# A change to a kernel

A Trainium2 kernel in raw Bass. Each change is traced through the code before it is run; then its result is given, and at the end why.

## The inputs

From the reference program:

~~~python
kernel_name = 'mk_decoder_postln_d2_seqx_r8_69ca25'
~~~

The reference program's inputs, by name, type and shape:

~~~text
x: float32 [4, 256, 256]
ctx_512: float32 [4, 256, 64]
L0_attn_w_q: float32 [256, 2048]
L0_attn_b_q: float32 [2048]
L0_attn_w_k: float32 [256, 2048]
L0_attn_b_k: float32 [2048]
L0_attn_w_v: float32 [256, 2048]
L0_attn_b_v: float32 [2048]
L0_attn_w_o: float32 [2048, 256]
L0_attn_b_o: float32 [256]
L0_xattn_Wq: float32 [64, 64]
L0_xattn_Wk: float32 [64, 64]
L0_xattn_gamma_raw: float32 []
L0_ffn_weight: float32 [256, 256]
L0_ffn_scale: float32 [256]
L0_ffn_expert_masks: float32 [32, 256, 256]
L0_ffn_router_w: float32 [32, 256]
L1_attn_Wq: float32 [256, 2048]
L1_attn_Wk: float32 [256, 512]
L1_attn_Wv: float32 [256, 512]
L1_attn_Wo: float32 [2048, 256]
L1_attn_head_scale: float32 [1, 16, 1, 1]
L1_xattn_W_k: float32 [64, 64]
L1_xattn_b_k: float32 [64]
L1_xattn_ln_gamma: float32 [256]
L1_xattn_ln_beta: float32 [256]
L1_ffn_w_router: float32 [256, 16]
L1_ffn_we1: float32 [16, 256, 128]
L1_ffn_we3: float32 [16, 256, 128]
L1_ffn_we2: float32 [16, 128, 256]
L1_ffn_ws1: float32 [256, 512]
L1_ffn_ws3: float32 [256, 512]
L1_ffn_ws2: float32 [512, 256]
~~~

## The kernel

This version passes the check below. Parts that the changes do not touch are left out, as marked.

~~~python
import concourse.bass as bass
from concourse import mybir
from contextlib import ExitStack
F32 = mybir.dt.float32
F32R = mybir.dt.float32r
BF16 = mybir.dt.bfloat16
ALU = mybir.AluOpType
ACT = mybir.ActivationFunctionType
AX = mybir.AxisListType
P = 128
B, T, D = 4, 256, 256
NT = B * T // P
KC = D // P
NTOK = B * T
HALF = NTOK // 2
BANK = 512
HEADS, DH = 16, 128
GROUP = 4
GROUPS = HEADS // GROUP
PASS_STEPS, STEPS = HEADS // 2, GROUP // 2
PAIRS_OF_HEADS = 2 * PASS_STEPS
# ... lines 22 to 29 left out
HALF_TILES = (range(0, NT // 2), range(NT // 2, NT))
# ... lines 31 to 50 left out
def decoder(nc, a, out):
    with ExitStack() as ctx:
# ... lines 53 to 55 left out
        def sem(name):
            if name.startswith("su_"):
                c.finished.append(nc.alloc_semaphore(name))
# ... lines 59 to 61 left out
        sb = lambda name, shape, dt=F32: ctx.enter_context(nc.sbuf_tensor(name, shape, dt))
        c.banks = [ctx.enter_context(nc.psum_tensor(f"bank{i}", [P, BANK], F32)) for i in range(8)]
# ... lines 64 to 90 left out
        c.raw = {n: sb(f"raw_{n}", [DH, GROUP, D] if n == "o" else [P, KC, GROUP * DH]) for n in "qkvo"}
        c.spare = sb("spare", [P, 4, 2 * BANK])
# ... lines 93 to 108 left out
        last = nc.tensor.matmul(out, l, r, start=start, stop=not start)
# ... lines 110 to 114 left out
def setup(c, weights):
    nc, a = c.nc, c.a
    with ExitStack() as ctx:
        sb = lambda name, shape, dt=F32: ctx.enter_context(nc.sbuf_tensor(name, shape, dt))
# ... lines 119 to 135 left out
        with nc.Block() as block:
            @block.sync
            def _(sp):
# ... lines 139 to 146 left out
                for i, n in enumerate(("b_q", "b_k", "b_v")):
                    sp.dma_start(bias_nat[i * HEADS:(i + 1) * HEADS], a[f"L0_attn_{n}"].rearrange("(h d) -> h d", d=DH)).then_inc(s_w, 16)
# ... lines 149 to 157 left out
            def _(pe):
# ... lines 159 to 194 left out
                for b in range(B):
                    for h in range(2):
                        cols = slice(b * T + h * P, b * T + (h + 1) * P)
                        keys = slice(b * T, (b + 1) * T)
# ... lines 199 to 201 left out
            def _(act):
                hi = Count(s_hi)
# ... lines 204 to 239 left out
            def _(dve):
                lo = Count(s_lo)
# ... lines 242 to 294 left out
class AttentionWeights:
    def __init__(self, c, layer):
        self.c, self.layer, self.rope = c, layer, layer == 1
        names = [f"L0_attn_w_{n}" for n in "qkvo"] if not self.rope else [f"L1_attn_W{n}" for n in "qkvo"]
        self.dram = {n: c.a[name].rearrange("(k p) n -> p k n", p=P) for n, name in zip("qkv", names)}
        self.dram["o"] = c.a[names[3]].rearrange("(h d) n -> d h n", d=DH)
        self.KH = 1 if self.rope else GROUP
        self.width = {"q": GROUP * DH, "k": self.KH * DH, "v": GROUP * DH, "o": GROUP}
    def __enter__(self):
        self.memory = ExitStack()
        sb = lambda name, shape, dt=F32: self.memory.enter_context(self.c.nc.sbuf_tensor(f"a{self.layer}_{name}", shape, dt))
# ... lines 306 to 314 stand in the diff
            self.cos, self.sin, self.scale_row = sb("cos", [P, T]), sb("sin", [P, T]), sb("scale_row", [P, HEADS])
            self.s_table = S("table")
            self.norm3, self.gain, self.place = Norm(self.c, "norm3", sb), sb("gain", [P, NT]), sb("place", [P, NT], mybir.dt.uint32)
            self.got = [self.c.sim[:, t] if t < NT // 2 else self.c.kvt[:, (t - NT // 2) * D:(t - NT // 2 + 1) * D] for t in range(NT)]
            self.s_got = [S(f"got{t}") for t in range(NT)]
            self.s_norm3, self.s_turn, self.s_turn_hi = S("norm3"), S("turn"), S("turn_hi")
        return self
    def __exit__(self, *error):
# ... lines 323 to 330 stand in the diff
    def sums(self, dve, tiles):
        nc, c, norm = self.c.nc, self.c, self.norm3
        for t in tiles:
            dve.wait_ge(self.s_got[t], 16)
# ... lines 335 to 338 left out
            nc.vector.bn_stats(norm.stats[:, t], c.x[:, t])
        if tiles.stop in (NT // 2, NT):
            norm.aggregate(dve, tiles.stop // (NT // 2) - 1)
    def root(self, pool, half):
        nc, norm, part = self.c.nc, self.norm3, slice(HALF_TILES[half].start, HALF_TILES[half].stop)
        pool.wait_ge(norm.s_var, half + 1)
        n = self.own.inc(nc.gpsimd.tensor_scalar(norm.shifted[:, part], norm.mv[:, part, 1], EPS, None, ALU.add))
        pool.wait_ge(self.own.sem, n)
        nc.gpsimd.tensor_tensor(norm.rstd[:, part], norm.shifted[:, part], self.c.half_neg[:, part], ALU.pow).then_inc(norm.s_rstd, 1)
# ... lines 348 to 354 stand in the diff
        if self.rope:
            a = self.c.a
            sp.dma_start(self.cos[:], a["cos"]).then_inc(self.s_table, 16)
            sp.dma_start(self.sin[:], a["sin"]).then_inc(self.s_table, 16)
            sp.dma_start(self.scale_row[:], a["L1_attn_head_scale"].rearrange("a h b c -> (a h b c)").partition_broadcast(P)).then_inc(self.s_table, 16)
    def split(self, pool, parts, done):
        nc = self.c.nc
        for hi, lo, raw in parts:
            n = self.own.inc(nc.gpsimd.tensor_tensor(hi, raw, self.c.one[:].unsqueeze(1).broadcast_to(list(raw.shape)), ALU.mult))
        pool.wait_ge(self.own.sem, n)
        for hi, lo, raw in parts:
            last = nc.gpsimd.tensor_tensor(lo, raw, f32(hi), ALU.subtract)
        last.then_inc(done, 1)
# ... lines 368 to 378 stand in the diff
        self.split(pool, [(self.hi[n][:], self.lo[n][:], self.raw[n][:])], done)
    def first_splits(self, pool):
        for s in range(STEPS):
            self.split_proj(pool, s)
    def second_splits(self, pool):
        self.split_all(pool, "v", 0, self.s_split_v)
class Masks:
    PAIRS, RAW = EXPERTS0 // 2, 2
    def __init__(self, c):
# ... lines 388 to 390 left out
        self.raw = [as_pair(flat(c.kv[:])), as_pair(c.kvt[:])]
        homes = [flat(home).bitcast(BF16) for home in (c.spare[:], c.small[:], c.raw["v"][:], c.raw["o"][:], c.raw["q"][:])]
        size = 2 * KC * D
        self.masked = [as_pair(home[:, at:at + size]) for home in homes for at in range(0, home.shape[-1], size)]
        self.AFTER_VALUES, self.AFTER_KEPT = 10, 12
        self.s_raw = [c.sem(f"mask_raw{i}") for i in range(self.RAW)]
        self.s_spare, self.s_masked = c.sem("mask_spare"), c.sem("masked")
    def load(self, sp, pair):
        if pair == 0:
            sp.wait_ge(self.s_spare, 1)
        elif pair >= self.RAW:
            sp.wait_ge(self.s_masked, pair - self.RAW + 1)
        for e in range(2):
            sp.dma_start(self.raw[pair % self.RAW][:, e], self.c.a["L0_ffn_expert_masks"][2 * pair + e].rearrange("(k p) i -> p k i", p=P)).then_inc(self.s_raw[pair % self.RAW], 16)
    def mask(self, pool, pair):
        pool.wait_ge(self.s_raw[pair % self.RAW], (pair // self.RAW + 1) * 32)
        wide = self.c.tern[:].unsqueeze(1).broadcast_to([P, 2, KC, D])
        self.nc.gpsimd.tensor_tensor(self.masked[pair], self.raw[pair % self.RAW], wide, ALU.mult).then_inc(self.s_masked, 1)
# ... lines 409 to 439 stand in the diff
    rope = layer == 1
    KH, units = weights.KH, weights.units
    s_raw, s_split_proj, s_split_v, s_split_o = weights.s_raw, weights.s_split_proj, weights.s_split_v, weights.s_split_o
    LAST = PAIRS_OF_HEADS - 1
    LAST_GROUP = LAST // STEPS
    PROJ_BEFORE = [sum(len(units(i)) for i in range(s)) for s in range(PAIRS_OF_HEADS + 1)]
    RING = 3
    number = ring_units(units, rope)
    def ring_bank(step, s, u):
# ... lines 449 to 461 stand in the diff
        ot_hi, ot_lo = sb("ot_hi", [DH, GROUP, HALF], F32R), sb("ot_lo", [DH, GROUP, HALF], F32R)
        neg_peak = sb("neg_peak", [P, NT])
        row_sum, row_inv = sb("row_sum", [P, 2, NT]), sb("row_inv", [P, 2, NT])
        if rope:
            cos, sin, scale_row, s_table = weights.cos, weights.sin, weights.scale_row, weights.s_table
            along, across = (c.sim[:, 4 * i:4 * i + 4].rearrange("p (u t) n -> p u (t n)", u=2) for i in range(2))
        else:
            doubled = [weights.raw[n][:].rearrange("p k n -> p (k n)") for n in "qk"]
            similar = [c.sim[:, 4 * half:4 * half + 4].rearrange("p t n -> p (t n)") for half in range(2)]
            work = [sb(f"work{i}", [P, T]) for i in range(2)]
            top8 = sb("top8", [P, 8])
        S = lambda name: c.sem(f"a{layer}_{name}")
        s_proj, s_v, s_pv, s_o = S("proj"), S("v"), S("pv"), S("o")
        s_taken = S("taken")
        s_ot_hi = S("ot_hi")
        s_vals = S("vals")
        s_scores, s_peak, s_exp, s_inv, s_norm = S("scores"), S("peak"), S("exp"), S("inv"), S("norm")
        s_pt, s_pt_free = S("pt"), S("pt_free")
        if rope:
            s_turns, s_rope = S("turns"), S("rope")
        if not rope:
            s_tanh, s_kept, s_kept_t, s_residual = S("tanh"), S("kept"), S("kept_t"), S("residual")
        def rows_of(i):
            return (0, B) if i == 0 else (B + 2 * (i - 1), 2)
        def scores_bank(b, q):
            return (0, b * P, P) if q == 0 else (1 + b // 2, (b % 2) * T, T)
        def vals_of(s):
            return vals[s // PASS_STEPS] if rope else vals[0]
        def vals_cols(s, j):
            at = head_of(s, j) // GROUP if rope else head_of(s, j) % GROUP
            return slice(at * DH, (at + 1) * DH)
# ... lines 493 to 502 stand in the diff
                    if not rope and g == LAST_GROUP:
                        for pair in range(4, 6):
                            c.masks.load(sp, pair)
                    sp.wait_ge(s_split_o, g)
                    weights.load(sp, "o", g)
                    if not rope and g >= 5:
                        for pair in ((0, 1), (2, 3), range(6, c.masks.PAIRS))[g - 5]:
                            c.masks.load(sp, pair)
# ... lines 511 to 514 left out
            def _(pool):
                def split_proj(s):
                    if s >= STEPS:
                        pool.wait_ge(s_proj, PROJ_BEFORE[s - STEPS + 1])
# ... lines 519 to 522 left out
                    weights.split_all(pool, "v", g, s_split_v)
                def split_o(g):
                    if g:
                        pool.wait_ge(s_o, g * 2)
                    weights.split_all(pool, "o", g, s_split_o)
# ... lines 528 to 534 stand in the diff
                    pool.wait_ge(c.s_ffn_weight, 16)
                    nc.gpsimd.tensor_scalar(c.clipped[:], c.ffn_weight[:], 2.0, 1.0, ALU.mult, ALU.min)
                    pool.drain()
                    nc.gpsimd.tensor_scalar(c.ffn_weight[:], c.clipped[:], -1.0, 12582912.0, ALU.max, ALU.add)
# ... lines 539 to 543 left out
                MASKED_AT = {10: (0, 1), 12: (2, 3), 13: (4, 5), 14: range(6, c.masks.AFTER_KEPT), LAST: range(c.masks.AFTER_KEPT, c.masks.PAIRS)}
# ... lines 545 to 554 left out
                def split_keys(part):
# ... lines 556 to 560 left out
                    elif part == 1:
                        nc.gpsimd.tensor_tensor(batches(c.kvt), batches(c.kvt), c.kvt_mean[:].unsqueeze(2).broadcast_to([P, B, T]), ALU.add)
                        pool.drain()
                        nc.gpsimd.tensor_tensor(weighted.rearrange("p (b t) -> p b t", b=B), batches(c.kvt), c.rows[:, ROW_GAMMA].unsqueeze(1).broadcast_to([P, B, T]), ALU.mult)
                    elif part == 2:
# ... lines 566 to 568 left out
                    elif part == 3:
# ... lines 570 to 573 left out
                if rope:
                    rotate(0)
# ... lines 576 to 578 left out
                if rope:
                    rotate(1)
                    weights.gather(pool, 1)
                else:
# ... lines 583 to 594 stand in the diff
                        weights.root(pool, 1)
                    if not rope and s % STEPS and s // STEPS < 4:
                        split_keys(s // STEPS)
                    if not rope and s == 9:
# ... lines 599 to 602 left out
            def _(pe):
                def claim(step, s, u):
                    n = number[step, s, u]
                    if n >= RING:
                        pe.wait_ge(s_taken, n - RING + 1)
                    return ring_bank(step, s, u)
                def proj(s, part):
                    if not part:
                        return
                    pe.wait_ge(s_split_proj, s + 1)
                    if rope and s == PASS_STEPS:
# ... lines 614 to 619 stand in the diff
                        for k in range(KC):
                            last = mm3(nc, bank[:], hi[:, k, at:at + DH], lo[:, k, at:at + DH], c.xt_hi[:, k, tokens(s)], c.xt_lo[:, k, tokens(s)], k == 0, k == KC - 1)
                        last.then_inc(s_proj, 1)
                def values_tile(s, t, bank):
                    at = tokens(s).start + t * P
                    cols = slice(at, at + P)
                    for k in range(KC):
                        last = mm3(nc, bank[:], c.xt_hi[:, k, cols], c.xt_lo[:, k, cols], weights.hi["v"][:, k], weights.lo["v"][:, k], k == 0, k == KC - 1)
                    last.then_inc(s_v, 1)
                def values(g):
                    if not rope:
                        pe.wait_ge(s_split_v, g + 1)
                    for t in range(NT // 2):
                        values_tile(PASS_STEPS if rope else g * STEPS, t, claim("v", g, t))
                def first_values(tiles):
                    pe.wait_ge(s_split_v, 1)
                    for t in tiles:
# ... lines 637 to 645 stand in the diff
                        pe.wait_ge(s_exp, s * NT)
# ... lines 647 to 659 stand in the diff
                    for slot in range(4 * banks.start, 4 * banks.stop):
                        b, j = slot // 3, slot % 3
                        turned = 3 * s + slot // 4
                        if slot % 4 == 0 and turned >= 2:
                            pe.wait_ge(s_pt_free, turned - 1)
                        if slot % 6 == 0:
                            pe.wait_ge(s_norm, 3 * s + b // 2 + 2)
                        i, at, width = scores_bank(b, min(j, 1))
                        at += P if j == 2 else 0
                        last = nc.tensor.transpose(c.banks[3 + turned % 2][:, slot % 4 * P:(slot % 4 + 1) * P], probs[s % 2][:, i, at:at + P], c.ident[:])
                        if slot % 4 == 3:
                            last.then_inc(s_pt, 1)
                def pv(s):
                    if rope:
                        if s >= PASS_STEPS:
                            pe.wait_ge(s_taken, taken("v", 1, NT // 2 - 1))
                    else:
                        pe.wait_ge(s_taken, taken("v", s // STEPS, NT // 2 - 1))
                    for j in range(2):
                        bank = claim("pv", s, j)
                        for i in range(2):
                            b = 2 * j + i
                            pe.wait_ge(s_pt_free, 3 * s + (3 * b + 2) // 4 + 1)
                            at = 3 * b * P
                            cols = vals_cols(s, j)
                            out = bank[:, i * T:(i + 1) * T]
                            nc.tensor.matmul(out, vals_of(s)[:, 2 * i, cols], probs_t[:, at:at + T], start=True, stop=False)
                            last = nc.tensor.matmul(out[:, P:], vals_of(s)[:, 2 * i + 1, cols], probs_t[:, at + T:at + T + P], start=False, stop=True)
                        last.then_inc(s_pv, 1)
                def output(g):
                    pe.wait_ge(s_split_o, g + 1)
                    pe.wait_ge(s_taken, taken("pv", g * STEPS + 1, 1))
# ... lines 692 to 699 left out
                def last_output(heads):
                    pe.wait_ge(s_split_o, LAST_GROUP + 1)
                    pe.wait_ge(s_exp, PAIRS_OF_HEADS * NT)
                    pe.wait_ge(s_taken, taken("pv", LAST - 1 + (heads.stop - 1) // 2, (heads.stop - 1) % 2))
                    for u in range(2):
                        if 0 in heads:
                            nc.tensor.matmul(c.banks[u][:], c.ident_bf[:], c.zero[:].broadcast_to([P, BANK]), start=True, stop=False)
                        for i in range(2):
                            cols = slice((2 * u + i) * P, (2 * u + i + 1) * P)
                            for h in heads:
                                last = mm3(nc, c.banks[u][:, i * D:(i + 1) * D], ot_hi[:, h, cols], ot_lo[:, h, cols], weights.hi["o"][:, h], weights.lo["o"][:, h],
# ... lines 711 to 713 left out
                def turn():
                    pe.wait_ge(weights.s_norm3, NT)
                    for k in range(KC):
                        bank = claim("turn", 0, k)
# ... lines 718 to 720 left out
                def kept_transposes():
                    pe.wait_ge(s_kept, 1)
                    pe.wait_ge(s_pt_free, 3 * PAIRS_OF_HEADS)
                    pe.wait_ge(s_taken, taken("pv", LAST, 1))
                    for b in range(B):
                        for i in range(2):
                            for j in range(2):
                                last = nc.tensor.transpose(c.banks[4 + b][:, i * T + j * P:i * T + (j + 1) * P], c.sim[:, 2 * b + j, i * P:(i + 1) * P], c.ident[:])
# ... lines 729 to 760 stand in the diff
                        if not rope:
                            values(s // STEPS + 1)
                        output(s // STEPS)
                    if rope and s == TURN_STEP:
                        turn()
# ... lines 766 to 770 left out
            def _(act):
                def exps(s):
                    for q in range(2):
                        for b in range(B):
                            i, at, width = scores_bank(b, q)
                            if at == 0:
                                act.wait_ge(s_peak, 3 * s + i + 1)
                            n = q * B + b
                            nc.scalar.activation(probs[s % 2][:, i, at:at + width], c.banks[i][:, at:at + width], ACT.Exp, bias=neg_peak[:, n:n + 1], scale=-1.0,
# ... lines 780 to 784 left out
                def pv(s):
                    for j in range(2):
                        act.wait_ge(s_pv, 2 * s + j + 1)
                        dst, src = ot_hi[:, s % STEPS * 2 + j], ring_bank("pv", s, j)[:]
                        head = head_of(s, j)
                        if rope:
                            last = nc.scalar.activation(dst, src, ACT.Copy, scale=scale_row[:, head:head + 1])
                        else:
                            last = nc.scalar.activation(dst, src, ACT.Identity, bias=c.bias_t[:, 2 * HEADS + head:2 * HEADS + head + 1])
                        last.then_inc(s_ot_hi, 1)
                def norm(s):
                    for i in range(3):
                        act.wait_ge(s_inv, 3 * s + i + 1)
                        n, rows = rows_of(i)
                        width = BANK // rows
                        for r in range(rows):
                            part = probs[s % 2][:, i, r * width:(r + 1) * width]
                            last = nc.scalar.activation(part, part, ACT.Copy, scale=row_inv[:, s % 2, n + r:n + r + 1])
                        last.then_inc(s_norm, 1)
                def turn():
                    for k in range(KC):
                        act.wait_ge(weights.s_turn, k + 1)
                        nc.scalar.activation(c.xt_hi[:, k, HALF:], ring_bank("turn", 0, k)[:], ACT.Copy).then_inc(weights.s_turn_hi, 1)
                def tanhs():
                    act.wait_ge(s_split_proj, PAIRS_OF_HEADS)
                    for half in range(2):
                        nc.scalar.activation(doubled[half], similar[half], ACT.Tanh, scale=0.5).then_inc(s_tanh, 1)
                def first_values(tiles):
                    for t in tiles:
                        act.wait_ge(s_v, t + 1)
                        src = c.banks[3 + t % 2] if rope else ring_bank("v", 0, t)
                        nc.scalar.activation(vals[0][:, t], src[:], ACT.Copy).then_inc(s_vals, 1)
                if rope:
# ... lines 818 to 824 stand in the diff
                norm(0)
                for s in range(LAST + 1):
                    late = s == LAST - 1 or rope and s % STEPS
                    if s < LAST and not late:
                        exps(s + 1)
# ... lines 830 to 839 stand in the diff
                    if not rope and s == LAST - 2:
                        tanhs()
            @block.vector
            def _(dve):
                def proj(s, u):
                    n = PROJ_BEFORE[s] + u
                    what, j = units(s)[u]
                    bank = ring_bank("proj", s, u)
                    dve.wait_ge(s_proj, n + 1)
                    if rope:
                        two = lambda ap: ap.rearrange("p (b t) -> p b t", b=2)
                        many = lambda ap, size: ap.unsqueeze(1).broadcast_to([size, 2, T])
                        if n >= 2:
                            dve.wait_ge(s_rope, n - 1)
                        nc.vector.tensor_tensor(two(along[:, n % 2]), two(bank[:]), many(cos[:], P), ALU.mult)
                        for to, at in ((0, HALF_BLOCK), (HALF_BLOCK, 0)):
                            last = nc.vector.tensor_tensor(two(across[to:to + HALF_BLOCK, n % 2]), two(bank[at:at + HALF_BLOCK]),
                                                           many(sin[at:at + HALF_BLOCK], HALF_BLOCK), ALU.mult)
                        last.then_inc(s_taken, 1)
                    else:
                        head = head_of(s, j) + (0 if what == "q" else HEADS)
                        bias = c.bias_t[:, head:head + 1]
                        if what == "q":
                            last = nc.vector.tensor_scalar(queries[:, j], bank[:], bias, SCALE, ALU.add, ALU.mult)
                        else:
                            last = nc.vector.tensor_scalar(keys[:, j], bank[:], bias, None, ALU.add)
                        last.then_inc(s_taken, 1)
# ... lines 867 to 869 left out
                def peaks(s):
                    for i in range(3):
                        dve.wait_ge(s_scores, 3 * s + i + 1)
                        n, rows = rows_of(i)
                        width = BANK // rows
                        mask = c.causal[:, 2 - width // P:].rearrange("p m k -> p (m k)")
                        for r in range(rows):
                            part = c.banks[i][:, r * width:(r + 1) * width]
                            last = nc.vector.tensor_tensor_reduce(part, part, mask, -1.0, 3e38, ALU.add, ALU.min, neg_peak[:, n + r:n + r + 1])
                        last.then_inc(s_peak, 1)
                def inverses(s):
                    for i in range(3):
                        n, rows = rows_of(i)
                        dve.wait_ge(s_exp, s * NT + n + rows)
                        nc.vector.reciprocal(row_inv[:, s % 2, n:n + rows], row_sum[:, s % 2, n:n + rows]).then_inc(s_inv, 1)
                def pv(s):
                    for j in range(2):
                        dve.wait_ge(s_ot_hi, 2 * s + j + 1)
                        head = head_of(s, j)
                        if rope:
                            factor, op = scale_row[:, head:head + 1], ALU.mult
                        else:
                            factor, op = c.bias_t[:, 2 * HEADS + head:2 * HEADS + head + 1], ALU.add
                        at = s % STEPS * 2 + j
                        nc.vector.scalar_tensor_tensor(ot_lo[:, at], ring_bank("pv", s, j)[:], factor, f32(ot_hi[:, at]), op,
                                                       ALU.subtract).then_inc(s_taken, 1)
                def turn():
                    for k in range(KC):
                        dve.wait_ge(weights.s_turn_hi, k + 1)
                        nc.vector.tensor_tensor(c.xt_lo[:, k, HALF:], ring_bank("turn", 0, k)[:], f32(c.xt_hi[:, k, HALF:]), ALU.subtract).then_inc(s_taken, 1)
# ... lines 900 to 919 left out
                PART = 2 * ROUNDS // STEPS
                def keep(tiles):
# ... lines 922 to 925 left out
                    for t in tiles:
                        last = nc.vector.scalar_tensor_tensor(c.sim[:, t], c.sim[:, t], c.thr[:, t:t + 1], doubled[t // 4][:, t % 4 * T:(t % 4 + 1) * T],
# ... lines 928 to 934 left out
                if rope:
                    dve.wait_ge(s_table, 48)
                    dve.wait_ge(s_turns, 2)
                for u in range(len(units(0))):
# ... lines 939 to 944 stand in the diff
                    search, rest = len(units(1)), 2 * ROUNDS - len(units(1))
                    for u in range(NT // 2):
# ... lines 947 to 954 stand in the diff
                    count = len(units(s + 2)) if s + 2 <= LAST else 0
# ... lines 956 to 975 stand in the diff
                    if rope and s == PASS_STEPS - 2:
                        for u in range(NT // 2):
                            values(1, u)
                    if s % STEPS and s < LAST:
                        if not rope:
                            for u in range(NT // 2):
                                values(s // STEPS + 1, u)
                        for u in range(2):
                            output(s // STEPS, u, ring_bank("o", s // STEPS, u))
# ... lines 985 to 988 left out
                    if rope and s == TURN_STEP:
                        turn()
                if not rope:
                    symmetric()
                for u in range(2):
                    output(LAST_GROUP, u, c.banks[u])
class Norm:
    def __init__(self, c, name, sb, summed=False):
# ... lines 997 to 1012 left out
    def means(self, pool):
        for half in range(2):
            part = slice(HALF_TILES[half].start, HALF_TILES[half].stop)
            pool.wait_ge(self.s_sum, half + 1)
            self.nc.gpsimd.tensor_scalar(self.neg_mean[:, part], self.sums[:, part], -1.0 / D, None, ALU.mult).then_inc(self.s_mean, 1)
# ... lines 1018 to 1023 left out
    def root(self, pool, half, eps=EPS, factor=1.0, squares=None):
        part = slice(HALF_TILES[half].start, HALF_TILES[half].stop)
# ... lines 1026 to 1031 left out
        last = self.nc.gpsimd.tensor_tensor(self.rstd[:, part], self.shifted[:, part], self.c.half_neg[:, part], ALU.pow)
# ... lines 1033 to 1044 left out
class Transposed:
    def __init__(self, c, name, like=None, base=0):
        self.c, self.nc, self.base = c, c.nc, base
        self.s_tr, self.s_hi, self.s_lo = (like.s_tr, like.s_hi, like.s_lo) if like else (c.sem(f"{name}_{n}") for n in ("tr", "hi", "lo"))
# ... lines 1049 to 1055 left out
    def act(self, act, halves=range(2)):
        for n, h, k in self.order(halves):
            act.wait_ge(self.s_tr, self.base + n + 1)
            self.nc.scalar.activation(self.c.xt_hi[:, k, h * HALF:(h + 1) * HALF], self.c.banks[4 + n][:], ACT.Copy).then_inc(self.s_hi, 1)
# ... lines 1060 to 1064 left out
    def wait(self, pe, half=1):
# ... lines 1066 to 1068 left out
class Router:
    def __init__(self, c, name, sb, w, experts, raw_banks, out, flat=None):
        self.c, self.nc, self.w, self.experts, self.raw_banks, self.out = c, c.nc, w, experts, raw_banks, out
        self.flat = flat if flat is not None else sb(f"{name}_flat", [2 * experts, NTOK])[:]
        self.s_raw, self.s_flat, self.s_logits = (c.sem(f"{name}_{n}") for n in ("raw", "flat", "logits"))
# ... lines 1074 to 1076 left out
    def raw_pe(self, pe, turned):
        for half, bank in enumerate(self.raw_banks):
# ... lines 1079 to 1084 left out
            last.then_inc(self.s_raw, 1)
# ... lines 1086 to 1092 left out
    def act(self, act):
        for half, bank in enumerate(self.raw_banks):
            act.wait_ge(self.s_raw, half + 1)
            self.nc.scalar.activation(self.flat[:, half * HALF:(half + 1) * HALF], bank[0:2 * self.experts], ACT.Copy).then_inc(self.s_flat, 1)
SLOTS0 = 64
TILES0 = 47
CHUNK = BANK // SLOTS0
CHUNKS = -(-TILES0 // CHUNK)
def graph_and_masked_experts(c, weights):
# ... lines 1102 to 1105 left out
    with ExitStack() as ctx:
        sb = lambda name, shape, dt=F32: ctx.enter_context(nc.sbuf_tensor(f"b_{name}", shape, dt))
# ... lines 1108 to 1116 left out
        numbers, first = sb("numbers", [P, NT, EXPERTS0]), sb("first", [P, NT])
# ... lines 1118 to 1133 left out
        S = lambda name: c.sem(f"b_{name}")
# ... lines 1135 to 1150 left out
        with nc.Block() as block:
# ... lines 1152 to 1189 left out
            def _(pe):
                def turn(pair):
# ... lines 1192 to 1195 left out
                    for k in range(KC):
                        for e in range(2):
                            for o in range(KC):
                                at = k * 2 * D + e * D + o * P
# ... lines 1200 to 1217 left out
                def products(q):
# ... lines 1219 to 1222 left out
                    for j in range(first_tile, stop):
# ... lines 1224 to 1227 left out
                        at = chunk_cols(q).start + j % CHUNK * SLOTS0
# ... lines 1229 to 1261 left out
            def _(act):
# ... lines 1263 to 1271 left out
                def evict(m):
                    act.wait_ge(s_out, m + 1)
                    r, part = m // 2, m % 2 * BANK
                    if r >= STAGES:
                        act.wait_ge(s_stored[r % STAGES], 16 * (r // STAGES))
                    width = len(tiles_of(m)) * D
                    nc.scalar.activation(staged[r % STAGES][:, part:part + width], c.banks[m % YBANKS][0:SLOTS0, 0:width], ACT.Copy).then_inc(s_y, 1)
# ... lines 1279 to 1296 left out
            def _(dve):
# ... lines 1298 to 1333 left out
                nc.vector.tensor_tensor(chosen[:, 0:NT], found[:], wide(first), ALU.is_equal).then_inc(s_chosen, 1)
# ... lines 1335 to 1374 left out
def cross_and_experts(c):
# ... lines 1376 to 1380 left out
    with ExitStack() as ctx:
        sb = lambda name, shape, dt=F32: ctx.enter_context(nc.sbuf_tensor(f"d_{name}", shape, dt))
# ... lines 1383 to 1395 left out
        raw = [sb(f"raw{i}", [P, 3, D]) for i in range(2)]
        w_hi, w_lo = ([sb(f"w_{n}{i}", [P, 3, D], F32R) for i in range(2)] for n in ("hi", "lo"))
        silu, act_full = sb("silu", [P, 2, HALF]), [sb(f"h{i}", [HID, NTOK]) for i in range(2)]
        h_hi, h_lo = ([sb(f"h_{n}{i}", [HID, NTOK], F32R) for i in range(2)] for n in ("hi", "lo"))
        S = lambda name: c.sem(f"d_{name}")
# ... lines 1401 to 1410 left out
        with nc.Block() as block:
            @block.sync
            def _(sp):
                sp.dma_start(wr[:], a["L1_ffn_w_router"].rearrange("(k p) e -> p k e", p=P)).then_inc(s_wr, 16)
                def load(j, done, first, third, second):
                    sp.wait_ge(s_split_up, done)
                    sp.dma_start(raw[j][:, 0].rearrange("p (k n) -> p k n", k=KC), first).then_inc(s_raw_up[j], 16)
                    sp.dma_start(raw[j][:, 1].rearrange("p (k n) -> p k n", k=KC), third).then_inc(s_raw_up[j], 16)
                    sp.wait_ge(s_split_down, done)
                    sp.dma_start(raw[j][:, 2], second).then_inc(s_raw_down[j], 16)
# ... lines 1421 to 1433 left out
            def _(pool):
# ... lines 1435 to 1442 left out
                def split(j, part, done):
                    width = part.stop - part.start
                    n = own.inc(nc.gpsimd.tensor_tensor(w_hi[j][:, part], raw[j][:, part], c.one[:].unsqueeze(1).broadcast_to([P, width, D]), ALU.mult))
                    pool.wait_ge(s_pool, n)
                    nc.gpsimd.tensor_tensor(w_lo[j][:, part], raw[j][:, part], f32(w_hi[j][:, part]), ALU.subtract).then_inc(done, 1)
# ... lines 1448 to 1460 left out
                def turn(i, more):
# ... lines 1462 to 1481 left out
            def _(pe):
# ... lines 1483 to 1494 left out
                for half in range(2):
                    pe.wait_ge(s_ot_lo, half + 1)
                    for hi, lo, banks, s_done in ((c.kvt_hi, c.kvt_lo, SIM, s_sim), (c.kvg_hi, c.kvg_lo, WEIGHTED, s_weighted)):
                        for b in range(2 * half, 2 * half + 2):
                            keys = slice(b * T, (b + 1) * T)
# ... lines 1500 to 1541 left out
            def _(act):
# ... lines 1543 to 1545 left out
                for h in range(2):
                    act.wait_ge(s_ot, h + 1)
                    nc.scalar.activation(ot[:, h * HALF:(h + 1) * HALF], c.banks[h][:], ACT.Copy).then_inc(s_ot_hi, 1)
# ... lines 1549 to 1575 left out
            def _(dve):
# ... lines 1577 to 1590 left out
                for half in range(2):
                    part = slice(HALF_TILES[half].start, HALF_TILES[half].stop)
# ... lines 1593 to 1600 left out
                    nc.vector.tensor_scalar(peak[:, part], peak[:, part], -1.0, None, ALU.mult).then_inc(s_peak, 1)
                for half in range(2):
                    part = slice(HALF_TILES[half].start, HALF_TILES[half].stop)
# ... lines 1604 to 1647 left out
                def add(i, j, units=range(OUT), norm=None):
                    for u in units:
                        dve.wait_ge(s_out, i * (2 * OUT) + (2 * OUT + j * OUT + u + 1))
                        for t in range(2 * u, 2 * u + 2):
                            g = flat[:, bass.ds(i * 2 + (t * PIECES + j), 1)]
                            last = nc.vector.scalar_tensor_tensor(c.x[:, t], c.banks[4 + u][:, (t % 2) * D:(t % 2 + 1) * D], g, c.x[:, t], ALU.mult, ALU.add,
                                                                  accum_out=norm.sums[:, t:t + 1] if norm else None)
                        if not norm:
                            last.then_inc(s_used, 1)
                        elif u == units[-1]:
                            last.then_inc(norm.s_sum, 1)
# ... lines 1659 to 1703 left out
~~~

## The check

Each version is built for the chip and then run in the instruction-level simulator with its race detector on. The run must end, and the outputs must be finite and agree with the reference within bounds. A version can fail by a data race, a semaphore race, a deadlock, NaN or inf, wrong values, a read of memory that it has not written, or a refusal by the build. The simulator fills memory that was never written with NaN and refuses most reads of bytes that still belong to an earlier tile.

## Change 1, to the kernel above

~~~diff
--- before.py
+++ after.py
@@ -306,9 +306,11 @@
         S = lambda name: self.c.sem(f"a{self.layer}_{name}")
         shape = {n: [P, KC, self.width[n]] for n in "qkv"} | {"o": [DH, GROUP, D]}
         self.raw = {n: self.c.raw[n][:] if n == "o" else self.c.raw[n][:, :, 0:self.width[n]] for n in "qkvo"}
+        self.raw_odd = {n: self.c.spare[:, i, 0:KC * self.width[n]].rearrange("p (k n) -> p k n", k=KC) for i, n in enumerate("qk")}
         self.hi = {n: sb(f"w{n}_hi", shape[n], F32R) for n in "qkvo"}
         self.lo = {n: sb(f"w{n}_lo", shape[n], F32R) for n in "qkvo"}
         self.s_raw = {n: S(f"raw_{n}") for n in "qkvo"}
+        self.s_raw_odd = {n: S(f"raw_odd_{n}") for n in "qk" if self.rope}
         self.s_split_proj, self.s_split_v, self.s_split_o = S("split_proj"), S("split_v"), S("split_o")
         self.own = Count(S("pool"))
         if self.rope:
@@ -323,8 +325,15 @@
         self.memory.close()
     def units(self, s):
         if self.rope:
-            return [("k", 0), ("q", 0), ("q", 1)] if s % 2 == 0 else [("q", 0), ("q", 1)]
+            first, ahead = s % PASS_STEPS == 0, s % STEPS and (s + 1) % PASS_STEPS
+            return [("k", 0)] * first + [("q", 0), ("q", 1)] + [("k", 0)] * bool(ahead)
         return [("k", 0), ("k", 1), ("q", 0), ("q", 1)]
+    def raw_of(self, n, g):
+        return self.raw_odd[n] if self.rope and n in "qk" and g % 2 else self.raw[n]
+    def loaded(self, n, g):
+        if self.rope and n in "qk":
+            return (self.s_raw_odd if g % 2 else self.s_raw)[n], (g // 2 + 1) * 16
+        return self.s_raw[n], (g + 1) * 16
     def gather(self, pool, half):
         for t in HALF_TILES[half]:
             self.c.nc.gpsimd.indirect_dma_start(self.got[t], None, self.c.y_sorted, bass.IndirectOffsetOnAxis(self.place[:, t:t + 1], 0)).then_inc(self.s_got[t], 16)
@@ -348,7 +357,7 @@
     def load(self, sp, n, g):
         width, at = self.width[n], g % GROUPS * self.width[n]
         part = self.dram[n][:, at:at + width] if n == "o" else self.dram[n][:, :, at:at + width]
-        sp.dma_start(self.raw[n][:], part).then_inc(self.s_raw[n], 16)
+        sp.dma_start(self.raw_of(n, g)[:], part).then_inc(self.loaded(n, g)[0], 16)
     def first_loads(self, sp, which="kqvo"):
         for n in which:
             self.load(sp, n, 0)
@@ -368,11 +377,11 @@
     def split_proj(self, pool, s):
         parts = []
         for n, heads in (("k", min(self.KH, 2)), ("q", 2)):
-            if (n, 0) in self.units(s):
-                pool.wait_ge(self.s_raw[n], (s // STEPS + 1) * 16)
+            if n == "q" or not self.rope or s % STEPS == 0:
+                pool.wait_ge(*self.loaded(n, s // STEPS))
                 at = s % STEPS * 2 * DH
                 part = slice(at, at + heads * DH)
-                parts.append((self.hi[n][:, :, part], self.lo[n][:, :, part], self.raw[n][:, :, part]))
+                parts.append((self.hi[n][:, :, part], self.lo[n][:, :, part], self.raw_of(n, s // STEPS)[:, :, part]))
         self.split(pool, parts, self.s_split_proj)
     def split_all(self, pool, n, g, done):
         pool.wait_ge(self.s_raw[n], g * 16 + 16)
@@ -409,31 +418,27 @@
 NORM_STEP, TURN_STEP = 4, 5
 def ring_units(units, rope):
     number = {}
-    def add(step, s, count):
-        for u in range(count):
+    def add(step, s, parts):
+        for u in parts:
             number[step, s, u] = len(number)
-    def proj(s):
-        if s < PAIRS_OF_HEADS:
-            add("proj", s, len(units(s)))
-    proj(0)
-    proj(1)
+    for s in range(2):
+        add("proj", s, range(len(units(s))))
     if not rope:
-        add("v", 0, NT // 2)
+        add("v", 0, range(NT // 2))
     for s in range(PAIRS_OF_HEADS):
         late = rope and s % STEPS
-        if not late:
-            proj(s + 2)
-        add("pv", s, 2)
-        if late:
-            proj(s + 2)
+        count = len(units(s + 2)) if s + 2 < PAIRS_OF_HEADS else 0
+        add("proj", s + 2, range(min(count, 1) if late else count))
+        add("pv", s, range(2))
+        add("proj", s + 2, range(1, count) if late else ())
         if rope and s == PASS_STEPS - 2:
-            add("v", 1, NT // 2)
+            add("v", 1, range(NT // 2))
         if s % STEPS and s < PAIRS_OF_HEADS - 1:
             if not rope:
-                add("v", (s + 1) // STEPS, NT // 2)
-            add("o", s // STEPS, 2)
+                add("v", (s + 1) // STEPS, range(NT // 2))
+            add("o", s // STEPS, range(2))
         if rope and s == TURN_STEP:
-            add("turn", 0, KC)
+            add("turn", 0, range(KC))
     return number
 def attention(c, layer, weights):
     nc, a = c.nc, c.a
@@ -449,13 +454,17 @@
         return c.banks[5 + number[step, s, u] % RING]
     def taken(step, s, u):
         return number[step, s, u] + 1
+    def group_of(s, what):
+        return (s + 1 if what == "k" else s) // STEPS
+    def defers(s):
+        return rope and s % STEPS == 0 and s not in (PASS_STEPS - 2, LAST - 1)
     def tokens(s):
         return slice(s // PASS_STEPS * HALF, (s // PASS_STEPS + 1) * HALF)
     def head_of(s, j):
         return s % PASS_STEPS * 2 + j
     with ExitStack() as ctx:
         sb = lambda name, shape, dt=F32: ctx.enter_context(nc.sbuf_tensor(f"a{layer}_{name}", shape, dt))
-        queries, keys = sb("queries", [DH, 2, HALF]), sb("keys", [DH, min(KH, 2), HALF])
+        queries, keys = sb("queries", [DH, 2, HALF]), sb("keys", [DH, 2, HALF])
         vals = [sb(f"vals{i}", [P, NT // 2, GROUP * DH]) for i in range(2 if rope else 1)]
         probs = [sb(f"probs{i}", [P, 3, BANK]) for i in range(2)]
         probs_t = sb("probs_t", [P, 3 * BANK])
@@ -493,10 +502,14 @@
         with nc.Block() as block:
             @block.sync
             def _(sp):
+                if rope:
+                    weights.load(sp, "q", 1)
+                    weights.load(sp, "k", 1)
                 for g in range(1, LAST_GROUP + 1):
-                    sp.wait_ge(s_split_proj, g * STEPS)
-                    weights.load(sp, "q", g)
-                    weights.load(sp, "k", g)
+                    if not rope or g < LAST_GROUP:
+                        sp.wait_ge(s_split_proj, g * STEPS)
+                        weights.load(sp, "q", g + rope)
+                        weights.load(sp, "k", g + rope)
                     if not rope:
                         sp.wait_ge(s_split_v, g)
                         weights.load(sp, "v", g)
@@ -528,7 +541,7 @@
                 def rotate(s):
                     for u, (what, j) in enumerate(units(s) if rope else ()):
                         n = PROJ_BEFORE[s] + u
-                        dst = (queries if what == "q" else keys)[:, j]
+                        dst = queries[:, j] if what == "q" else keys[:, group_of(s, what) % 2]
                         pool.wait_ge(s_taken, taken("proj", s, u))
                         nc.gpsimd.tensor_tensor(dst, along[:, n % 2], across[:, n % 2], ALU.add).then_inc(s_rope, 1)
                 def ternary():
@@ -583,12 +596,16 @@
                     pool.wait_ge(c.s_rows, 4 * 16)
                     nc.gpsimd.tensor_tensor(c.x[:], c.x[:], c.rows[:, ROW_BO].unsqueeze(1).broadcast_to([P, NT, D]), ALU.add).then_inc(s_residual, 1)
                 for s in range(LAST + 1):
-                    if s % STEPS:
+                    if not rope and s % STEPS:
                         split_o(s // STEPS)
+                    if rope and s % STEPS == 0 and s + 2 <= LAST:
+                        rotate(s + 2)
                     if s + 3 <= LAST:
                         split_proj(s + 3)
-                    if s + 2 <= LAST:
+                    if rope and s % STEPS and s + 2 <= LAST:
                         rotate(s + 2)
+                    if rope and s % STEPS == 0:
+                        split_o(s // STEPS)
                     if s % STEPS == 0 and s < LAST - 1 and not rope:
                         split_v(s // STEPS + 1)
                     if rope and s == NORM_STEP - 1:
@@ -614,6 +631,8 @@
                         pe.wait_ge(s_taken, taken("turn", 0, KC - 1))
                     for u in part:
                         what, j = units(s)[u]
+                        if rope and what == "k":
+                            pe.wait_ge(s_split_proj, group_of(s, what) * STEPS + 1)
                         bank = claim("proj", s, u)
                         hi, lo = weights.hi[what], weights.lo[what]
                         at = (s % STEPS * 2 + j) * DH if what == "q" or not rope else 0
@@ -637,9 +656,11 @@
                         if t >= 2:
                             pe.wait_ge(s_vals, t - 1)
                         values_tile(0, t, c.banks[3 + t % 2])
+                def keys_of(s, j):
+                    return keys[:, group_of(s, "q") % 2 if rope else j]
                 def scores(s):
                     if rope:
-                        pe.wait_ge(s_rope, PROJ_BEFORE[s + 1])
+                        pe.wait_ge(s_rope, PROJ_BEFORE[s] + 1 + max(u for u, unit in enumerate(units(s)) if unit[0] == "q"))
                     else:
                         pe.wait_ge(s_taken, taken("proj", s, len(units(s)) - 1))
                     if s:
@@ -647,13 +668,13 @@
                     for b in range(B):
                         j, row = b // 2, b % 2 * T
                         i, at, width = scores_bank(b, 0)
-                        last = nc.tensor.matmul(c.banks[i][:, at:at + width], queries[:, j, row:row + P], keys[:, j % keys.shape[1], row:row + width], start=True, stop=True)
+                        last = nc.tensor.matmul(c.banks[i][:, at:at + width], queries[:, j, row:row + P], keys_of(s, j)[:, row:row + width], start=True, stop=True)
                     last.then_inc(s_scores, 1)
                     for b in range(B):
                         j, row = b // 2, b % 2 * T
                         i, at, width = scores_bank(b, 1)
                         out = c.banks[i][:, at:at + width]
-                        last = nc.tensor.matmul(out, queries[:, j, row + P:row + T], keys[:, j % keys.shape[1], row:row + width], start=True, stop=True)
+                        last = nc.tensor.matmul(out, queries[:, j, row + P:row + T], keys_of(s, j)[:, row:row + width], start=True, stop=True)
                         if at + width == BANK:
                             last.then_inc(s_scores, 1)
                 def transposes(s, banks):
@@ -729,32 +750,30 @@
                         last.then_inc(s_kept_t, 1)
                 proj(0, range(len(units(0))))
                 if rope:
-                    first_values(range(0, 2))
+                    first_values(range(0, 3))
                 scores(0)
                 proj(1, range(len(units(1))))
                 if rope:
-                    first_values(range(2, 4))
+                    first_values(range(3, 4))
                     pe.wait_ge(s_vals, NT // 2)
                 else:
                     values(0)
                 for s in range(LAST + 1):
                     late = rope and s % STEPS
                     count = len(units(s + 2)) if s + 2 <= LAST else 0
-                    early = 0 if rope or not count else count - 1
+                    early = max(count - 1, 0)
                     if s < LAST:
                         scores(s + 1)
                     else:
                         last_output(range(0, 2))
                     if not late:
                         proj(s + 2, range(0, early))
-                    if early:
-                        transposes(s, range(0, 2))
-                    if not late:
-                        proj(s + 2, range(early, count))
-                    transposes(s, range(2 if early else 0, 3))
+                    transposes(s, range(0, 2))
+                    proj(s + 2, range(0, min(count, 1)) if late else range(early, count))
+                    transposes(s, range(2, 3))
                     pv(s)
                     if late:
-                        proj(s + 2, range(count))
+                        proj(s + 2, range(1, count))
                     if rope and s == PASS_STEPS - 2:
                         values(1)
                     if s % STEPS and s < LAST:
@@ -818,7 +837,7 @@
                     act.wait_ge(s_table, 48)
                     nc.scalar.activation(cos[:], cos[:], ACT.Copy, scale=SCALE ** 0.5).then_inc(s_turns, 1)
                     nc.scalar.activation(sin[:], sin[:], ACT.Copy, scale=SCALE ** 0.5).then_inc(s_turns, 1)
-                early = 2 if rope else 0
+                early = 3 if rope else 0
                 first_values(range(0, early))
                 exps(0)
                 first_values(range(early, NT // 2))
@@ -830,10 +849,12 @@
                     pt(s)
                     if s == LAST - 1:
                         exps(s + 1)
+                    if defers(s):
+                        norm(s + 1)
                     pv(s)
                     if s < LAST - 1 and late:
                         exps(s + 1)
-                    if s < LAST:
+                    if s < LAST and not defers(s):
                         norm(s + 1)
                     if rope and s == TURN_STEP:
                         turn()
@@ -939,6 +960,8 @@
                     proj(0, u)
                 peaks(0)
                 for u in range(len(units(1))):
+                    if rope and u == 2:
+                        inverses(0)
                     proj(1, u)
                     threshold(NT - 1, u, u + 1)
                 if not rope:
@@ -947,8 +970,8 @@
                         dve.wait_ge(s_vals, u + 1)
                         dve.sem_inc(s_taken, 1)
                         threshold(NT - 1, search + rest * u // (NT // 2), search + rest * (u + 1) // (NT // 2))
-                inverses(0)
                 if not rope:
+                    inverses(0)
                     dve.wait_ge(s_residual, 1)
                 for s in range(LAST + 1):
                     late = rope and s % STEPS
@@ -956,20 +979,29 @@
                     tile, search = s // STEPS, s % STEPS * PART
                     if s < LAST:
                         peaks(s + 1)
+                    if late and defers(s - 1):
+                        pv(s - 1)
+                    if late and count:
+                        proj(s + 2, 0)
                     if not late:
                         for u in range(count):
+                            if rope and u == count - 1:
+                                inverses(s + 1)
                             proj(s + 2, u)
                             if s < 2 * (NT - 1):
                                 threshold(tile, search + 2 * u, search + 2 * u + 2)
                         if s < 2 * (NT - 1):
                             threshold(tile, search + 2 * count, search + PART)
-                        if s < LAST:
+                        if s < LAST and not (rope and count):
                             inverses(s + 1)
-                    pv(s)
+                    if not defers(s):
+                        pv(s)
                     if late:
-                        for u in range(count):
+                        for u in range(1, count):
+                            if u == 2:
+                                inverses(s + 1)
                             proj(s + 2, u)
-                        if s < LAST:
+                        if s < LAST and count < 3:
                             inverses(s + 1)
                     if not rope and s == LAST - 1:
                         keep(range(NT))
~~~

### Trace

1. Hunks in order.
- `raw_odd` is a view of `c.spare` rows 0 and 1. New semaphores `raw_odd_q` and `raw_odd_k` serve layer 1.
- `units` moves each k unit of groups 1-3 and 5-7 one step ahead. `raw_of` and `loaded` pick buffer and count.
- `load` and `split_proj` use them.
- `ring_units` renumbers banks 5-7, with one odd-step unit before pv.
- `group_of` and `defers` are new; `keys` gets two slots in rope.
- sp prefetches one group ahead.
- Pool reorders rotate, split_proj and split_o.
- PE adds a k-split wait, reads `keys_of`, relaxes the `s_rope` wait and puts three values tiles early.
- ACT takes three early tiles and moves norm before pv on some steps.
- DVE moves inverses and defers pv.

2. Run `units` for rope. Step 0 gives k,q,q; 1 gives q,q,k; 2 q,q; 3 q,q,k; 4 q,q; 5 q,q,k; 6 and 7 q,q; 8 k,q,q; then 9, 11 and 13 end in k; 14 and 15 q,q. `PROJ_BEFORE` is 0,3,6,8,11,13,16,18,20,23,26,28,31,33,36,38,40. `group_of` on the k units gives 0,1,2,3,4,5,6,7, so each group gets one k unit, and its `tokens(s)` lies in the right half.

3. Raw buffers. q takes 2*512 = 1024 elements, exactly one row of `spare`; k takes 256. Group 1 goes to odd with count 16, group 2 to even with 32, group 7 to odd with 64. In the loop sp waits `s_split_proj >= 2g`, then loads g+1 over group g-1, whose last split is step 2g-1, count 2g. The last load is g = 6, group 7. Each semaphore has only one load outstanding.
Does anything live in `c.spare` during layer 1? Its whole width is a home of `masked` in layer 0, so no older data survives there. Other users could be in lines left out; the printed ones show none.

4. Weight hazard on `hi["k"]`. The split for group g is step 2g, which waits `s_proj >= PROJ_BEFORE[2g-1]`. The reader of group g-1 is in proj(2g-3), or proj(0) for group 0 and proj(8) for group 4. Group 5 splits at step 10 and waits 23, which includes proj(8). Reads of the new group wait `group_of * STEPS + 1`: 3 for proj(1), 5 for proj(3). That closes both directions.

5. Can proj(1) unit 2 hang on split_proj(2)? The loop's first split is split_proj(3) and `first_splits` does 0 and 1, so split 2 is in a left-out prologue line; the gap between `rotate(0)` and `rotate(1)` has room for it, but its exact place is not printed. It needs `s_proj >= 3`, met by proj(0). In loop trips, odd s runs split_proj(s+3) before rotate(s+2), so at s=1 split 4 precedes the rotation of proj(3) unit 2.

6. Ring order. Numbers: proj0 0-2, proj1 3-5, proj2 6-7, pv0 8-9, proj3 u0 10, pv1 11-12, proj3 u1,u2 13-14, o0 15-16, proj4 17-18.
PE issues at s=0: proj2, then pv0. At s=1 it issues proj3 u0, pv1, proj3 u1,u2, output. This matches.
DVE takes proj2, then at s=1 pv(0), proj3 u0, pv(1), u1, u2, output. This matches too.
At s=6 proj8 is 40-42, pv6 43-44, v1 45-48. `defers(6)` is false, so pv6 is taken before the values. At s=14 count is 0 and nothing is deferred; s=15 takes pv(15). Every deferral is collected by the next odd step.

7. Deadlock from the deferral? At s=1 PE's proj3 u0 claims 10 and needs taken 8, given by proj2. pv1 needs 9 and 10, given by DVE's pv(0), which needs ACT's pv(0). ACT first runs norm(1), which needs inverses(1). DVE issues those at proj2's last unit, after u0, and PE computes u0 before its transposes. DVE's peaks(2) needs scores(2): `s_exp >= 16` and `s_rope >= 8`. rotate(2) is in pool trip 0, ahead of split_o(0). No cycle forms.

8. Odd trip: inverses(2) sits before proj3 u2 on DVE and needs exps(2). ACT runs that after pv(1), whose PE work came earlier. Claim 16 for output needs taken 14, proj3 u1. For count 2, s=5 and 13, inverses follow the loop through `count < 3`. At s=6 inverses(7) come at u=2. At s=14 `not (rope and count)` issues inverses(15). Each step has exactly one call; step 0 gets it at u=2 of proj(1).

9. Prologue. PE's values tile 2 reuses bank 3 after `s_vals >= 1`; ACT evicts three tiles before exps(0), so that wait is met. Tile 3 follows proj(1), and ACT takes it after exps(0). norm(0) needs inverses(0), which needs only exps(0). PE waits `s_vals >= 4` before transposes touch banks 3 and 4.

10. Keys slots. Group 2's k is rotated into slot 0 after DVE took proj3 u2, and DVE ran peaks(2) before it, so scores(0) and scores(1) are finished. Group 3 overwrites slot 1 after peaks(4); the last reader is scores(3). Group 4 goes to slot 0 after peaks(7); scores(5) read it last. Group 5 goes to slot 1 after peaks(8), past scores(7).
scores(2) waits 6+1+1 = 8, which covers the k at rope count 6. scores(8) waits 20+1+2 = 23. Queries are overwritten only after peaks of the prior step, on odd steps too.

11. `along` and `across` alternate by n; DVE waits `s_rope >= n - 1`. For proj8 u2, n=22 needs 21, from pool trip 6, where rotate(8) comes first. proj4 u1, n=12, needs 11, met by rotate(3) in trip 1.

12. split_o(g) now sits at pool trip 2g and waits `s_o >= 2g`, from output(g-1) at PE trip 2g-1. That trip needs at most the work of pool trip 2g-2 (rotate(2g), split_proj(2g+1), split_o(g-1)), and, where proj(2g+1) has a k unit, split_proj(2g+2), in pool trip 2g-1. At g=7 the trip is 14, so last_output's count of 8 arrives.

13. ACT's norm(s+1) ahead of pv(s) rewrites `probs[(s+1) % 2]`, which exps(s+1) filled earlier on the same trip and PE reads only after `s_norm`. ot_hi of group g+1 is written after PE's pv, issued after output(g), and the Trainium skill's TensorE page has matmuls completing in program order.

14. Layer 0: `early` is 3 or 0 as before, and transposes split 0-2 and 2-3 keep the order. sp's `g + rope` is g, with the old waits. `raw_of` returns the old buffer. Space grows by 2 KiB per partition in rope for `keys`; the total cannot be formed from the printed lines.

15. Forecast. No fault was found. The riskiest access is the early rotation of a k unit into the alternate keys slot, closed by `peaks(s + 1)` ahead of the `s_taken` increment. The loop's prefetch into `c.spare` is closed by `sp.wait_ge(s_split_proj, g * STEPS)`. What remains is unseen space and the unseen place of split_proj(2). A pass is expected.

Verdict before the run: it passes the check (chance of passing: 86 in 100).

### Result

The version passed the check. It also gave the right result on a Trainium2 chip.

## Why change 1 passed

A near version failed with a semaphore race:

~~~text
SemaphoreRace: Pool (I-5572) waits for semaphore $146 a1_raw_k >= 32, which can be met by SP (I-5529) (incremented it to 32) and also by SP (I-5532) (incremented it to 48): on hardware the wait may pass after either.
~~~

From that version to this one:

~~~diff
--- before.py
+++ after.py
@@ -311,4 +311,5 @@
         self.lo = {n: sb(f"w{n}_lo", shape[n], F32R) for n in "qkvo"}
         self.s_raw = {n: S(f"raw_{n}") for n in "qkvo"}
+        self.s_raw_odd = {n: S(f"raw_odd_{n}") for n in "qk" if self.rope}
         self.s_split_proj, self.s_split_v, self.s_split_o = S("split_proj"), S("split_v"), S("split_o")
         self.own = Count(S("pool"))
@@ -330,4 +331,8 @@
     def raw_of(self, n, g):
         return self.raw_odd[n] if self.rope and n in "qk" and g % 2 else self.raw[n]
+    def loaded(self, n, g):
+        if self.rope and n in "qk":
+            return (self.s_raw_odd if g % 2 else self.s_raw)[n], (g // 2 + 1) * 16
+        return self.s_raw[n], (g + 1) * 16
     def gather(self, pool, half):
         for t in HALF_TILES[half]:
@@ -353,5 +358,5 @@
         width, at = self.width[n], g % GROUPS * self.width[n]
         part = self.dram[n][:, at:at + width] if n == "o" else self.dram[n][:, :, at:at + width]
-        sp.dma_start(self.raw_of(n, g)[:], part).then_inc(self.s_raw[n], 16)
+        sp.dma_start(self.raw_of(n, g)[:], part).then_inc(self.loaded(n, g)[0], 16)
     def first_loads(self, sp, which="kqvo"):
         for n in which:
@@ -374,5 +379,5 @@
         for n, heads in (("k", min(self.KH, 2)), ("q", 2)):
             if n == "q" or not self.rope or s % STEPS == 0:
-                pool.wait_ge(self.s_raw[n], (s // STEPS + 1) * 16)
+                pool.wait_ge(*self.loaded(n, s // STEPS))
                 at = s % STEPS * 2 * DH
                 part = slice(at, at + heads * DH)
~~~

The easiest place to break was the raw prefetch, which keeps two groups of weights in flight. SP issues `weights.load(sp, "k", 1)` at once. It issues group 2 after `s_split_proj >= 2`, which counts only the splits of steps 0 and 1. Pool's wait for group 1 comes in `split_proj(2)`, and nothing orders it, or the first load's increment, before that second load.

In the near version both loads incremented `self.s_raw[n]`. The message names exactly this: `a1_raw_k >= 32` can be met by I-5529 (to 32) or I-5532 (to 48).

The rule is in the message and in the Trainium skill's DMA page: two DMAs in flight on one semaphore can satisfy a wait with the later one's engine completions, so each in-flight slot that is waited for on its own needs its own semaphore.

`loaded` supplies that. Group 1 waits for 16 on the odd semaphore. Its next increment is group 3's load, issued only after `s_split_proj >= 4`, once steps 2 and 3 have waited and split. Group 2 waits for 32 on the even one, and group 4's load needs `s_split_proj >= 6`. The same SP wait protects the bytes in `raw_odd` and `raw`. The version passed the simulator and separately gave the right result on a chip.

The trace in hindsight. The forecast was right. Step 3 decided it: it gives odd groups their own count, 16 for group 1 and 64 for group 7, and states "Each semaphore has only one load outstanding", which is the property the near version lacked. Step 15 ranks the `keys` slot as the riskiest access and the prefetch second; the near run failed at the prefetch. Step 5 placed `split_proj(2)` in left-out prologue lines, and steps 3 and 14 left other users of `c.spare` and the space total open. The pass shows that none of these broke this build or run.

To carry over. When a change prefetches one load further ahead into a second buffer, check that each load in flight that is waited for on its own has its own semaphore, and that the next increment of that semaphore is ordered after every wait for the previous one or after the previous increment itself.
